# A change to a kernel

A Trainium2 kernel in raw Bass for eight cores. Each change is traced through the code before it is run; then its result is given, and at the end why.

## The inputs

From the reference program:

~~~python
kernel_name = 'mk_seq_postln_d1_jaxref_2048_fbcebd'
def setup_inputs(seed: int = 0):
    np.random.seed(seed)
    _w = jnp.asarray
    def _L0_attn_setup():
        import jax, jax.numpy as jnp
        import numpy as np
        D_MODEL = 2048
        N_HEADS = 16
        HEAD_DIM = D_MODEL // N_HEADS
        NEG_BIG = -1e+30
        key = jax.random.key(seed)
        ks = jax.random.split(key, 9)
        B, T = (2, 2048)
        s_in = 1.0 / np.sqrt(D_MODEL)
        s_hd = 1.0 / np.sqrt(D_MODEL)
        return {'q_input': jax.random.normal(ks[0], (B, T, D_MODEL), dtype=jnp.float32), 'Wq': jax.random.normal(ks[1], (D_MODEL, D_MODEL), dtype=jnp.float32) * s_in, 'bq': jnp.zeros((D_MODEL,), dtype=jnp.float32), 'Wk': jax.random.normal(ks[2], (HEAD_DIM, D_MODEL), dtype=jnp.float32) * s_in, 'bk': jnp.zeros((HEAD_DIM,), dtype=jnp.float32), 'Wv': jax.random.normal(ks[3], (HEAD_DIM, D_MODEL), dtype=jnp.float32) * s_in, 'bv': jnp.zeros((HEAD_DIM,), dtype=jnp.float32), 'Wo': jax.random.normal(ks[4], (D_MODEL, D_MODEL), dtype=jnp.float32) * s_hd, 'bo': jnp.zeros((D_MODEL,), dtype=jnp.float32)}
    _L0_attn_in = _L0_attn_setup()
    def _L0_ffn_setup():
        import jax, jax.numpy as jnp
        import numpy as np
        B, S, D, H = (4, 2048, 2048, 8192)
        def fwht(x):
            orig_shape = x.shape
            n = orig_shape[-1]
            x = x.reshape(-1, n)
            h = 1
            while h < n:
                xb = x.reshape(-1, n // (2 * h), 2, h)
                a = xb[:, :, 0, :]
                b = xb[:, :, 1, :]
                x = jnp.stack([a + b, a - b], axis=2).reshape(-1, n)
                h *= 2
            scale = jnp.asarray(1.0 / np.sqrt(n), dtype=x.dtype)
            return (x * scale).reshape(orig_shape)
        key = jax.random.key(seed)
        kx, k1, k2, k3 = jax.random.split(key, 4)
        x = jax.random.normal(kx, (B, S, D), dtype=jnp.float32)
        W1 = jax.random.normal(k1, (H, D), dtype=jnp.float32) * (1.0 / np.sqrt(D))
        W2 = jax.random.normal(k2, (D, H), dtype=jnp.float32) * (1.0 / np.sqrt(H))
        W3 = jax.random.normal(k3, (H, D), dtype=jnp.float32) * (1.0 / np.sqrt(D))
        return {'x': x, 'W1': W1, 'W2': W2, 'W3': W3}
    _L0_ffn_in = _L0_ffn_setup()
    _d = {
        "L0_attn_q_input": _L0_attn_in["q_input"],
        "L0_attn_Wq": _L0_attn_in["Wq"],
        "L0_attn_bq": _L0_attn_in["bq"],
        "L0_attn_Wk": _L0_attn_in["Wk"],
        "L0_attn_bk": _L0_attn_in["bk"],
        "L0_attn_Wv": _L0_attn_in["Wv"],
        "L0_attn_bv": _L0_attn_in["bv"],
        "L0_attn_Wo": _L0_attn_in["Wo"],
        "L0_attn_bo": _L0_attn_in["bo"],
        "L0_ffn_W1": _L0_ffn_in["W1"],
        "L0_ffn_W2": _L0_ffn_in["W2"],
        "L0_ffn_W3": _L0_ffn_in["W3"],
    }
    _x0 = _d["L0_attn_q_input"]
    _d["L0_attn_q_input"] = jax.random.normal(jax.random.fold_in(jax.random.key(seed), 1), (2, 4096, 2048), dtype=_x0.dtype)
    del _x0
    return _d
~~~

## The kernel

This version passes the check below. Parts that the changes do not touch are left out, as marked.

~~~python
import contextlib
import numpy as np
import ml_dtypes
import concourse.bass as bass
import concourse.mybir as mybir
from concourse.bass_utils import run_bass_kernel_spmd
F32 = mybir.dt.float32
BF16 = mybir.dt.bfloat16
U8 = mybir.dt.uint8
AF = mybir.ActivationFunctionType
AX = mybir.AxisListType
B, T, D, HN, HD, HF = 2, 4096, 2048, 16, 128, 8192
DC = D // 128
J = 8
NG = 4
SC = float(1.0 / np.sqrt(128.0))
FW = float(1.0 / np.sqrt(8192.0))
NEG = -1.0e30
EPS_LN = 1.0e-5
def build_program():
    nc = bass.Bass("TRN2", target_bir_lowering=False)
    XBT = nc.dram_tensor("XBT", [D, T], BF16, kind="ExternalInput")
    XTOWN = nc.dram_tensor("XTOWN", [128, DC * 1024], BF16, kind="ExternalInput")
    XOWN = nc.dram_tensor("XOWN", [1024, D], F32, kind="ExternalInput")
    WQS = nc.dram_tensor("WQS", [4, 128, 16 * 512], BF16, kind="ExternalInput")
    WKS = nc.dram_tensor("WKS", [128, DC * 128], BF16, kind="ExternalInput")
    WVS = nc.dram_tensor("WVS", [128, DC * 128], BF16, kind="ExternalInput")
    WOS = nc.dram_tensor("WOS", [4, 128, 16 * 512], BF16, kind="ExternalInput")
    W1S = nc.dram_tensor("W1S", [64, 128, DC * 128], BF16, kind="ExternalInput")
    W3S = nc.dram_tensor("W3S", [64, 128, DC * 128], BF16, kind="ExternalInput")
    W2T = nc.dram_tensor("W2T", [HF, D], BF16, kind="ExternalInput")
    BQC = nc.dram_tensor("BQC", [128, 16], F32, kind="ExternalInput")
    BKC = nc.dram_tensor("BKC", [128, 1], F32, kind="ExternalInput")
    BVC = nc.dram_tensor("BVC", [128, 1], F32, kind="ExternalInput")
    BOR = nc.dram_tensor("BOR", [1, D], F32, kind="ExternalInput")
    CONSTI = nc.dram_tensor("CONSTI", [128, 448], BF16, kind="ExternalInput")
    MASKI = nc.dram_tensor("MASKI", [128, 2048], F32, kind="ExternalInput")
    EPSI = nc.dram_tensor("EPSI", [128, 2], F32, kind="ExternalInput")
    OUT = nc.dram_tensor("OUT", [J, 128, D], F32, kind="ExternalOutput")
    W2P = nc.dram_tensor("W2P", [2, 64, 128, 1024], BF16)
    X1S = nc.dram_tensor("X1S", [J, 128, D], F32)
    stack = contextlib.ExitStack()
    with stack:
        ent = stack.enter_context
        def sem(name):
            return ent(nc.semaphore(name))
        GA = ent(nc.sbuf_tensor("GA", [128, 196608], U8))
        CB = ent(nc.sbuf_tensor("CB", [128, 448], BF16))
        BQ = ent(nc.sbuf_tensor("BQ", [128, 16], F32))
        BK = ent(nc.sbuf_tensor("BK", [128, 1], F32))
        BV = ent(nc.sbuf_tensor("BV", [128, 1], F32))
        BO2 = ent(nc.sbuf_tensor("BO2", [1, 2 * D], BF16))
        RR = ent(nc.sbuf_tensor("RR", [1, 1024], F32))
        RB2 = ent(nc.sbuf_tensor("RB2", [1, 1024], BF16))
        LNS = ent(nc.sbuf_tensor("LNS", [128, 64], F32))
        EPSB = ent(nc.sbuf_tensor("EPSB", [128, 2], F32))
        pb = [ent(nc.psum_tensor("pb%d" % i, [128, 512], F32)) for i in range(8)]
        dCB = sem("dCB")
        dMask = sem("dMask")
        dBQ = sem("dBQ")
        dEPS = sem("dEPS")
# ... lines 62 to 71 left out
        dP0in = [sem("dP0in%d" % i) for i in range(2)]
        dP0out = [sem("dP0out%d" % i) for i in range(2)]
        dWO = [sem("dWO%d" % i) for i in range(2)]
        dSpill = [sem("dSpill%d" % i) for i in range(2)]
        dW1 = [sem("dW1%d" % i) for i in range(2)]
        dW3 = [sem("dW3%d" % i) for i in range(2)]
        dW2 = [sem("dW2%d" % i) for i in range(4)]
        dX1 = [sem("dX1%d" % i) for i in range(2)]
        dOUT = [sem("dOUT%d" % i) for i in range(2)]
        tK = sem("tK")
        tV = sem("tV")
        tVT = sem("tVT")
        tP0 = sem("tP0")
        tQ = sem("tQ")
        tQK = sem("tQK")
        tRS = sem("tRS")
        tRB = sem("tRB")
        tO = sem("tO")
        tXT = sem("tXT")
        tG = sem("tG")
        tL = sem("tL")
        tH = sem("tH")
        tDtau = sem("tDtau")
        tDend = sem("tDend")
        vBOd = sem("vBOd")
        vBOc = sem("vBOc")
        vP0 = sem("vP0")
        vMask = sem("vMask")
        vPair = sem("vPair")
# ... lines 101 to 105 left out
        vAggr = sem("vAggr")
        vMR = sem("vMR")
        vNB = sem("vNB")
        vXC = sem("vXC")
        vHM = sem("vHM")
        vD = sem("vD")
        sK = sem("sK")
        sV = sem("sV")
        sVT = sem("sVT")
        sP0 = sem("sP0")
        sQ = sem("sQ")
        sE = sem("sE")
        sLn = sem("sLn")
        sRs = sem("sRs")
        sNM = sem("sNM")
        sXC = sem("sXC")
        sXT = sem("sXT")
        sSil = sem("sSil")
        sHid = sem("sHid")
        block = ent(nc.Block())
        GB = GA.bitcast(BF16)
        GF = GA.bitcast(F32)
        def vb(off, n):
            return GB[:, off // 2: off // 2 + n]
        def vf(off, n):
            return GF[:, off // 4: off // 4 + n]
        O_R = 0
        O_XTB = 0
        O_WQ = 0
        O_HID = 0
        O_KT = 65536
        O_VP = 73728
        O_MASK = 81920
        O_PB = 90112
        O_RECB = 98304
        O_VT = 102400
        O_P0 = 104448
        O_S1 = 104448
        O_KSQ = 120832
        O_B = 131072
        O_C = 163840
        R = vf(O_R, J * D)
# ... lines 148 to 153 left out
        qT = vb(O_B, DC * 1024)
        woB = [vb(O_B + i * 16384, 8192) for i in range(2)]
        x1T = vb(O_B, DC * 1024)
        S1g = vf(O_B, 4 * D)
        xTown = vb(O_C, DC * 1024)
        attnT = vb(O_C, DC * 1024)
        hid = vb(O_HID, 64 * 1024)
        S1 = [vf(O_S1 + i * 8192, 2048) for i in range(2)]
        p0_wi = [vb(O_P0 + k * 4096, 2048) for k in range(2)]
        p0_st = [vb(O_P0 + 8192 + k * 4096, 2048) for k in range(2)]
        wkB = vb(O_B, 2048)
        wvB = vb(O_B + 4096, 2048)
        xtb = [vb(O_XTB + i * 16384, 8192) for i in range(2)]
        wqb = [vb(O_WQ + i * 16384, 8192) for i in range(2)]
        x1tm = [vb(O_KSQ + i * 4096, 2048) for i in range(2)]
        w1b = [vb(O_C + i * 4096, 2048) for i in range(2)]
        w3b = [vb(O_C + 8192 + i * 4096, 2048) for i in range(2)]
        silu = [vf(O_C + 16384 + i * 4096, 1024) for i in range(2)]
        hbuf = [vb(O_C + 24576 + i * 2048, 1024) for i in range(2)]
        NW2 = 4
        w2pb = [vb(O_C + i * 2048, 1024) for i in range(NW2)]
        x1rl = [vf(O_C + 8192 + i * 4096, 1024) for i in range(2)]
        outst = [vf(O_C + 16384 + i * 8192, 2048) for i in range(2)]
        IDN = CB[:, 0:128]
        H128 = CB[:, 128:256]
        H64 = CB[0:64, 256:320]
        H64B = CB[64:128, 256:320]
        ONEC = CB[:, 320:321]
        ONER = CB[0:1, 320:448]
        NU = J * NG
        NP0 = 64
        P0U = 16
        def n_exp(k, g):
            return NG * 4 * (k * (k + 1) // 2) + g * 4 * (k + 1)
        N_EXP = n_exp(J, 0)
        E_SW = n_exp(P0U // NG, P0U % NG)
        def score_bank(n):
            return (0, 1)[n % 2] if n < E_SW else (0, 1, 6, 7)[(n - E_SW) % 4]
        def tensor(e):
            def mm(out, lhsT, rhs, start, stop, tp=None):
                if tp is None:
                    return e.matmul(out, lhsT, rhs, start=start, stop=stop,
                                    skip_group_check=True)
                return e.matmul(out, lhsT, rhs, start=start, stop=stop,
                                skip_group_check=True, tile_position=tp)
            def p0_step(j):
                if j >= NP0:
                    return
                wi = p0_wi[j % 2]
                e.wait_ge(dP0in[j % 2], 32 * (j // 2 + 1))
                for q4 in range(4):
                    ps = pb[6 + q4 % 2]
                    if q4 < 2:
                        if j > 0:
                            e.wait_ge(vP0 if j % 2 == 0 else sP0, 4 * ((j - 1) // 2) + q4 + 3)
                    else:
                        e.wait_ge(sP0 if j % 2 == 0 else vP0, 4 * (j // 2) + q4 - 1)
                    mm(ps[0:64, :], H64, wi[0:64, q4 * 512:q4 * 512 + 512], True, True, tp=(0, 0))
                    mm(ps[64:128, :], H64B, wi[64:128, q4 * 512:q4 * 512 + 512], True, True,
                       tp=(64, 64)).then_inc(tP0, 1)
# ... lines 214 to 265 left out
            pair = 0
            def rb(u):
                e.wait_ge(vRS, 4 * u + 2)
                if u > 0:
                    e.wait_ge(vRec, u)
                mm(pb[5][:], ONER, RB2[0:1, 0:512], True, False)
                e.wait_ge(vRS, 4 * u + 4)
                mm(pb[5][:], ONER, RB2[0:1, 512:1024], False, True).then_inc(tRB, 1)
            for k in range(J):
                for g in range(NG):
                    u = k * NG + g
                    ntile = 4 * (k + 1)
                    n0 = n_exp(k, g)
                    def av(it):
                        nn = n0 + it
                        if it == 0 and u >= 2:
# ... lines 282 to 318 left out
            for oc in range(4):
                sl = oc % 2
                e.wait_ge(dWO[sl], 16 * (oc // 2 + 1))
                for k in range(J):
# ... lines 323 to 326 left out
                    elif oc > 0:
                        e.wait_ge(vO, (oc - 1) * J + (k + 6 if k < 2 else k) + 1)
                    for h in range(HN):
                        mm(po[:], attnT[:, h * 1024 + k * 128:h * 1024 + k * 128 + 128],
                           woB[sl][:, h * 512:h * 512 + 512], h == 0, False)
                    mm(po[:], ONER, BO2[0:1, oc * 512:oc * 512 + 512], False, False)
                    mm(po[:], ONER, BO2[0:1, 2048 + oc * 512:2048 + oc * 512 + 512],
                       False, True).then_inc(tO, 1)
            for k in range(J):
                for c4 in range(4):
# ... lines 337 to 350 left out
                    m.then_inc(tXT, 1)
            def h128(tau):
                sl = tau % 2
                for th in range(2):
                    e.wait_ge(vHM, 2 * tau + th + 1)
                    mm(pb[4 * sl + th][:], H128, hbuf[sl][:, th * 512:th * 512 + 512],
                       True, True).then_inc(tH, 1)
            e.wait_ge(sXT, 4 * J)
            for tau in range(64):
# ... lines 360 to 362 left out
                for c in range(DC):
                    for th in range(2):
                        if c == 0 and tau >= 2:
                            e.wait_ge(sHid, 2 * (tau - 2) + th + 1)
                        m = mm(pb[base + th][:], w1b[sl][:, c * 128:c * 128 + 128],
                               x1T[:, c * 1024 + th * 512:c * 1024 + th * 512 + 512],
                               c == 0, c == DC - 1)
                        if c == DC - 1:
                            m.then_inc(tG, 1)
                e.wait_ge(dW3[sl], 16 * (tau // 2 + 1))
                for c in range(DC):
                    for th in range(2):
                        if c == 0 and tau >= 2:
                            e.wait_ge(vHM, 2 * (tau - 2) + th + 1)
                        m = mm(pb[base + 2 + th][:], w3b[sl][:, c * 128:c * 128 + 128],
                               x1T[:, c * 1024 + th * 512:c * 1024 + th * 512 + 512],
                               c == 0, c == DC - 1)
                        if c == DC - 1:
                            m.then_inc(tL, 1)
                if tau > 0:
                    h128(tau - 1)
            h128(63)
            e.wait_ge(sHid, 128)
            for tg in range(2):
                for dh in range(2):
                    ps_ = 2 * tg + dh
                    for tau in range(64):
                        t = ps_ * 64 + tau
                        e.wait_ge(dW2[t % NW2], 16 * (t // NW2 + 1))
                        for tt in range(4):
                            k = tg * 4 + tt
                            for th in range(2):
                                if tau == 0 and ps_ > 0:
                                    e.wait_ge(vD, 8 * (ps_ - 1) + 2 * tt + th + 1)
                                m = mm(pb[tt * 2 + th][:],
                                       hid[:, tau * 1024 + k * 128:tau * 1024 + k * 128 + 128],
                                       w2pb[t % NW2][:, th * 512:th * 512 + 512],
                                       tau == 0, tau == 63)
                            if tau == 63:
                                m.then_inc(tDend, 1)
                            elif tt == 3:
                                m.then_inc(tDtau, 1)
        def vector(e):
            def p0_step(j):
                if j >= NP0 or j % 2 == 0:
                    return
                for q4 in range(4):
                    e.wait_ge(tP0, 4 * j + q4 + 1)
                    if q4 == 0 and j >= 2:
                        e.wait_ge(dP0out[1], 32 * (j // 2))
                    e.tensor_copy(p0_st[1][:, q4 * 512:q4 * 512 + 512],
                                  pb[6 + q4 % 2][:]).then_inc(vP0, 1)
            e.wait_ge(dBOh, 16)
            for cc in range(4):
                sl = slice(cc * 512, cc * 512 + 512)
                e.wait_ge(dBOr, 16 * (cc + 1))
                if cc > 0:
                    e.wait_ge(vBOc, cc)
                e.tensor_sub(RR[0:1, 512:1024], RR[0:1, 0:512], BO2[0:1, sl]).then_inc(vBOd, 1)
                e.wait_ge(vBOd, cc + 1)
                e.tensor_copy(BO2[0:1, 2048 + cc * 512:2048 + cc * 512 + 512],
                              RR[0:1, 512:1024]).then_inc(vBOc, 1)
# ... lines 425 to 428 left out
            attn4 = attnT.rearrange("p (h x) -> p h x", x=1024)
            def fin(u):
                k, g = u // NG, u % NG
                e.wait_ge(tRB, u + 1)
                if u >= 2:
                    e.wait_ge(vAT, u - 1)
                e.reciprocal(recB[u % 2], pb[5][:]).then_inc(vRec, 1)
                e.wait_ge(vRec, u + 1)
                if u == 0:
                    e.wait_ge(tQ, 16)
                e.tensor_mul(attn4[:, 4 * g:4 * g + 4, k * 128:k * 128 + 128],
                             pb[2 + g % 2][:], recB[u % 2]).then_inc(vAT, 1)
            e.wait_ge(dMask, 16)
            e.wait_ge(vBOc, 4)
            for k in range(J):
                for g in range(NG):
                    u = k * NG + g
                    ntile = 4 * (k + 1)
                    n0 = n_exp(k, g)
                    def pair_of(it):
                        p = (n0 + it) // 2
                        e.wait_ge(sE, n0 + it + 1)
                        if p >= 2:
                            e.wait_ge(tRS, p - 1)
                        e.tensor_add(pbuf[6 + p % 2], pbuf[(n0 + it - 1) % 6],
                                     pbuf[(n0 + it) % 6]).then_inc(vPair, 1)
# ... lines 455 to 481 left out
            for oc in range(4):
                for k in range(J):
                    e.wait_ge(tO, oc * J + k + 1)
                    e.tensor_add(R[:, k * 2048 + oc * 512:k * 2048 + oc * 512 + 512],
                                 pb[k % 6][:],
                                 R[:, k * 2048 + oc * 512:k * 2048 + oc * 512 + 512]).then_inc(vO, 1)
            def stats(x, i):
                st = LNS[:, (i % 2) * 32:(i % 2) * 32 + 32]
                for cc in range(4):
                    e.bn_stats(st[:, cc * 6:cc * 6 + 6],
                               x[:, cc * 512:cc * 512 + 512]).then_inc(vBN, 1)
                e.wait_ge(vBN, 4 * i + 4)
                e.bn_aggr(st[:, 24:26], st[:, 0:24]).then_inc(vAggr, 1)
                e.wait_ge(sRs, i + 1)
                e.tensor_mul(st[:, 28:29], st[:, 24:25], st[:, 27:28]).then_inc(vMR, 1)
                e.wait_ge(vMR, i + 1)
                e.tensor_scalar_mul(st[:, 29:30], st[:, 28:29], -1.0).then_inc(vNB, 1)
            for k in range(J):
                e.wait_ge(vO, 3 * J + k + 1)
                if k >= 2:
                    e.wait_ge(sNM, k - 1)
                stats(R[:, k * 2048:k * 2048 + 2048], k)
                e.wait_ge(sNM, k + 1)
                if k >= 2:
                    e.wait_ge(tXT, 4 * (k - 1))
                e.tensor_copy(x1tm[k % 2][:, 1024:2048], S1[k % 2][:, 1024:2048]).then_inc(vXC, 1)
            for tau in range(64):
                sl = tau % 2
                for th in range(2):
                    if th == 0 and tau >= 2:
                        e.wait_ge(tH, 2 * (tau - 1))
                    e.wait_ge(sSil, 2 * tau + th + 1)
                    e.wait_ge(tL, 2 * tau + th + 1)
                    e.tensor_mul(hbuf[sl][:, th * 512:th * 512 + 512],
                                 silu[sl][:, th * 512:th * 512 + 512],
                                 pb[4 * sl + 2 + th][:]).then_inc(vHM, 1)
            for tg in range(2):
                for dh in range(2):
                    ps_ = 2 * tg + dh
                    for tt in range(4):
                        if tg == 1 and dh == 0:
                            e.wait_ge(sNM, J + tt + 1)
                        e.wait_ge(tDend, 4 * ps_ + tt + 1)
                        e.wait_ge(dX1[dh], 16 * (4 * tg + tt + 1))
                        for th in range(2):
                            o = tt * 2048 + dh * 1024 + th * 512
                            e.tensor_add(S1g[:, o:o + 512], pb[tt * 2 + th][:],
                                         x1rl[dh][:, th * 512:th * 512 + 512]).then_inc(vD, 1)
                for tt in range(4):
                    i = J + 4 * tg + tt
                    e.wait_ge(vD, 8 * (2 * tg + 1) + 2 * tt + 2)
                    e.wait_ge(sNM, i - 1)
                    stats(S1g[:, tt * 2048:tt * 2048 + 2048], i)
        def scalar(e):
            def p0_step(j):
                if j >= NP0 or j % 2 == 1:
                    return
                for q4 in range(4):
                    e.wait_ge(tP0, 4 * j + q4 + 1)
                    if q4 == 0 and j >= 2:
                        e.wait_ge(dP0out[0], 32 * (j // 2))
                    e.copy(p0_st[0][:, q4 * 512:q4 * 512 + 512],
                           pb[6 + q4 % 2][:]).then_inc(sP0, 1)
# ... lines 545 to 547 left out
            for blk in range(8):
                sl = blk % 2
                e.wait_ge(tK, blk + 1)
                e.activation(kT[:, blk * 512:blk * 512 + 512], pb[sl][:], AF.Identity,
                             bias=BK[:]).then_inc(sK, 1)
                e.wait_ge(tV, blk + 1)
                if blk >= 2:
                    e.wait_ge(tVT, 4 * (blk - 1))
                e.activation(vTs[sl], pb[2 + sl][:], AF.Identity, bias=BV[:]).then_inc(sV, 1)
                for st in range(4):
                    sig = blk * 4 + st
                    e.wait_ge(tVT, sig + 1)
                    e.copy(vP[:, sig * 128:sig * 128 + 128],
                           pb[4 + st % 2][:, 0:128]).then_inc(sVT, 1)
                p0_step(j0)
                p0_step(j0 + 1)
                j0 += 2
            e.wait_ge(dBQ, 16)
            for h in range(HN):
                bset = 0 if h % 2 == 0 else 2
                e.wait_ge(tQ, h + 1)
                for th in range(2):
                    e.activation(qT[:, h * 1024 + th * 512:h * 1024 + th * 512 + 512],
                                 pb[bset + th][:], AF.Identity, bias=BQ[:, h:h + 1]).then_inc(sQ, 1)
                p0_step(j0)
                j0 += 1
            nmask = 0
            for k in range(J):
                for g in range(NG):
                    ntile = 4 * (k + 1)
                    n0 = n_exp(k, g)
                    for it in range(ntile):
# ... lines 580 to 587 left out
                        e.activation(pbuf[nn % 6], pb[score_bank(nn)][:], AF.Exp,
                                     scale=SC).then_inc(sE, 1)
                    p0_step(j0)
                    p0_step(j0 + 1)
                    j0 += 2
            def rstd(i):
                st = LNS[:, (i % 2) * 32:(i % 2) * 32 + 32]
                e.wait_ge(vAggr, i + 1)
                e.activation(st[:, 26:27], st[:, 25:26], AF.Ln, bias=EPSB[:, 1:2]).then_inc(sLn, 1)
                e.wait_ge(sLn, i + 1)
                e.activation(st[:, 27:28], st[:, 26:27], AF.Exp, scale=-0.5).then_inc(sRs, 1)
                e.wait_ge(sRs, i + 1)
                e.wait_ge(vNB, i + 1)
                return st
            e.wait_ge(dEPS, 16)
            e.wait_ge(tO, 4 * J)
            e.wait_ge(dP0out[0], 32 * 32)
            e.wait_ge(dP0out[1], 32 * 32)
            for k in range(J):
# ... lines 607 to 611 left out
                e.activation(S1[k % 2], R[:, k * 2048:k * 2048 + 2048], AF.Identity,
                             bias=st[:, 29:30], scale=st[:, 27:28]).then_inc(sNM, 1)
                e.wait_ge(sNM, k + 1)
                if k >= 2:
                    e.wait_ge(tXT, 4 * (k - 1))
                e.copy(x1tm[k % 2][:, 0:1024], S1[k % 2][:, 0:1024]).then_inc(sXC, 1)
                for c4 in range(4):
# ... lines 619 to 621 left out
                    e.copy(dst, pb[4 + c4 % 2][:].rearrange("p (c x) -> p c x", x=128)).then_inc(sXT, 1)
            def hid_out(tau):
                sl = tau % 2
                for th in range(2):
                    e.wait_ge(tH, 2 * tau + th + 1)
                    e.activation(hid[:, tau * 1024 + th * 512:tau * 1024 + th * 512 + 512],
                                 pb[4 * sl + th][:], AF.Identity, scale=FW).then_inc(sHid, 1)
            for i in range(2):
                e.wait_ge(dSpill[i], 64)
            for tau in range(64):
                sl = tau % 2
                for th in range(2):
                    if th == 0 and tau > 0:
                        hid_out(tau - 1)
                    e.wait_ge(tG, 2 * tau + th + 1)
                    if th == 0 and tau >= 2:
                        e.wait_ge(vHM, 2 * (tau - 1))
                    e.activation(silu[sl][:, th * 512:th * 512 + 512], pb[4 * sl + th][:],
                                 AF.Silu).then_inc(sSil, 1)
            hid_out(63)
            for tg in range(2):
                for tt in range(4):
                    i = J + 4 * tg + tt
                    m = 4 * tg + tt
                    st = rstd(i)
                    if m >= 2:
                        e.wait_ge(dOUT[m % 2], 16 * (m // 2))
                    e.activation(outst[m % 2], S1g[:, tt * 2048:tt * 2048 + 2048], AF.Identity,
                                 bias=st[:, 29:30], scale=st[:, 27:28]).then_inc(sNM, 1)
        def gpsimd(e):
            srcs = W2T.rearrange("(a i) d -> i a d", i=128)
            def p0_step(j):
                if j >= NP0:
                    return
                wi = p0_wi[j % 2]
                if j >= 2:
                    e.wait_ge(tP0, 4 * (j - 1))
                e.dma_start(wi[0:64, :], srcs[2 * j]).then_inc(dP0in[j % 2], 16)
                e.dma_start(wi[64:128, :], srcs[2 * j + 1]).then_inc(dP0in[j % 2], 16)
# ... lines 661 to 689 left out
            for oc in range(4):
                sl = oc % 2
                if oc >= 2:
                    e.wait_ge(tO, J * (oc - 1))
                e.dma_start(woB[sl], WOS[oc]).then_inc(dWO[sl], 16)
            e.wait_ge(tO, 4 * J)
            for tau in range(64):
                sl = tau % 2
                if tau >= 2:
                    e.wait_ge(tG, 2 * (tau - 1))
                e.dma_start(w1b[sl], W1S[tau]).then_inc(dW1[sl], 16)
                if tau >= 2:
                    e.wait_ge(tL, 2 * (tau - 1))
                e.dma_start(w3b[sl], W3S[tau]).then_inc(dW3[sl], 16)
            e.wait_ge(vHM, 128)
            e.wait_ge(tH, 128)
            for tg in range(2):
                for dh in range(2):
                    for tt in range(4):
                        k = tg * 4 + tt
                        if k >= 1:
                            if tt > 0:
                                e.wait_ge(vD, 8 * (2 * tg + dh) + 2 * tt)
                            else:
                                e.wait_ge(vD, 8 * (2 * (tg - 1) + dh) + 8)
                        e.dma_start(x1rl[dh], X1S[k][:, dh * 1024:dh * 1024 + 1024]).then_inc(dX1[dh], 16)
                for tt in range(4):
                    m = 4 * tg + tt
                    e.wait_ge(sNM, J + m + 1)
                    e.dma_start(OUT[m], outst[m % 2]).then_inc(dOUT[m % 2], 16)
            for i in range(2):
                e.wait_ge(dOUT[i], 64)
        def sync(e):
            dsts = W2P.rearrange("a t i d -> i t a d", i=128)
            def p0_step(j):
                if j >= NP0:
                    return
                stb = p0_st[j % 2]
                sA = stb[0:64, :].rearrange("p (a d) -> p a d", a=2)
                sB = stb[64:128, :].rearrange("p (a d) -> p a d", a=2)
                e.wait_ge(sP0 if j % 2 == 0 else vP0, 4 * (j // 2) + 4)
                e.dma_start(dsts[2 * j], sA).then_inc(dP0out[j % 2], 16)
                e.dma_start(dsts[2 * j + 1], sB).then_inc(dP0out[j % 2], 16)
            e.dma_start(CB[:], CONSTI[:]).then_inc(dCB, 16)
            e.dma_start(maskP, MASKI[:]).then_inc(dMask, 16)
            e.dma_start(BQ[:], BQC[:]).then_inc(dBQ, 16)
            e.dma_start(EPSB[:], EPSI[:]).then_inc(dEPS, 16)
            e.dma_start(BK[:], BKC[:]).then_inc(dBK, 16)
            e.dma_start(BV[:], BVC[:]).then_inc(dBV, 16)
            for cc in range(4):
                if cc > 0:
                    e.wait_ge(vBOd, cc)
                e.dma_start(RR[0:1, 0:512], BOR[0:1, cc * 512:cc * 512 + 512]).then_inc(dBOr, 16)
            for j in range(32):
                p0_step(j)
            e.wait_ge(tQ, 16)
            e.dma_start(R.rearrange("p (j d) -> p j d", j=J),
                        XOWN.rearrange("(j p) d -> p j d", p=128)).then_inc(dR, 16)
            for j in range(32, NP0):
                p0_step(j)
            for k in range(J):
                e.wait_ge(sNM, k + 1)
                e.dma_start(X1S[k], S1[k % 2]).then_inc(dSpill[k % 2], 16)
            for i in range(2):
                e.wait_ge(dP0out[i], 32 * 32)
            e.wait_ge(vHM, 128)
            e.wait_ge(tH, 128)
            for t in range(256):
                if t >= NW2:
                    ps_, tau = (t - NW2) // 64, (t - NW2) % 64
                    if tau == 63:
                        e.wait_ge(tDend, 4 * (ps_ + 1))
                    else:
                        e.wait_ge(tDtau, 63 * ps_ + tau + 1)
                dh, tau = (t // 64) % 2, t % 64
                e.dma_start(w2pb[t % NW2], W2P[dh, tau]).then_inc(dW2[t % NW2], 16)
            for i in range(2):
                e.wait_ge(dOUT[i], 64)
        block.tensor(tensor)
        block.vector(vector)
        block.scalar(scalar)
        block.gpsimd(gpsimd)
        block.sync(sync)
    return nc
def _host_inputs(inputs):
    f32 = np.float32
# ... lines 776 to 787 left out
    C = np.ascontiguousarray
    bfc = ml_dtypes.bfloat16
    WQS = C(Wq.reshape(4, 512, 16, 128).transpose(0, 3, 2, 1)).reshape(4, 128, 16 * 512).astype(bfc)
    WOS = C(Wo.reshape(4, 512, 16, 128).transpose(0, 3, 2, 1)).reshape(4, 128, 16 * 512).astype(bfc)
    WKS = C(Wk.reshape(128, 16, 128).transpose(2, 1, 0)).reshape(128, 16 * 128).astype(bfc)
    WVS = C(Wv.reshape(128, 16, 128).transpose(2, 1, 0)).reshape(128, 16 * 128).astype(bfc)
# ... lines 794 to 801 left out
    CONST = np.zeros((128, 448), dtype=bf)
    CONST[:, 0:128] = np.eye(128, dtype=bf)
    def hadamard(n):
        M = np.array([[1.0]], dtype=np.float32)
        while M.shape[0] < n:
            M = np.block([[M, M], [M, -M]])
        return M
# ... lines 809 to 816 left out
    for core in range(8):
# ... lines 818 to 825 left out
        for q in range(4):
            m = np.where(q * 128 + sp >= r * 128 + tp, NEG, 0.0).astype(f32)
            maskP[:, q * 512:(q + 1) * 512] = np.tile(m, (1, 4))
# ... lines 829 to 836 left out
    return in_maps
def kernel(**inputs):
    in_maps = _host_inputs(inputs)
    nc = build_program()
    res = run_bass_kernel_spmd(nc, in_maps, core_ids=list(range(8)))
    out = np.empty((B, T, D), dtype=np.float32)
    for core in range(8):
        b, r = core // 4, core % 4
        o = np.asarray(res.results[core]["OUT"])
        for j in range(J):
            t0 = (4 * j + r) * 128
            out[b, t0:t0 + 128, :] = o[j]
    return out
~~~

## The check

Each version is built for the chip and then run in the instruction-level simulator with its race detector on. The run must end, and the outputs must be finite and agree with the reference within bounds. A version can fail by a data race, a semaphore race, a deadlock, NaN or inf, wrong values, a read of memory that it has not written, or a refusal by the build. The simulator fills memory that was never written with NaN and refuses most reads of bytes that still belong to an earlier tile.

## Change 1, to the kernel above

~~~diff
--- before.py
+++ after.py
@@ -3,6 +3,7 @@
 import ml_dtypes
 import concourse.bass as bass
 import concourse.mybir as mybir
+from concourse.alu_op_type import AluOpType as ALU
 from concourse.bass_utils import run_bass_kernel_spmd
 F32 = mybir.dt.float32
 BF16 = mybir.dt.bfloat16
@@ -52,7 +53,7 @@
         BO2 = ent(nc.sbuf_tensor("BO2", [1, 2 * D], BF16))
         RR = ent(nc.sbuf_tensor("RR", [1, 1024], F32))
         RB2 = ent(nc.sbuf_tensor("RB2", [1, 1024], BF16))
-        LNS = ent(nc.sbuf_tensor("LNS", [128, 64], F32))
+        LNS = ent(nc.sbuf_tensor("LNS", [128, 192], F32))
         EPSB = ent(nc.sbuf_tensor("EPSB", [128, 2], F32))
         pb = [ent(nc.psum_tensor("pb%d" % i, [128, 512], F32)) for i in range(8)]
         dCB = sem("dCB")
@@ -75,9 +76,9 @@
         dSpill = [sem("dSpill%d" % i) for i in range(2)]
         dW1 = [sem("dW1%d" % i) for i in range(2)]
         dW3 = [sem("dW3%d" % i) for i in range(2)]
-        dW2 = [sem("dW2%d" % i) for i in range(4)]
-        dX1 = [sem("dX1%d" % i) for i in range(2)]
-        dOUT = [sem("dOUT%d" % i) for i in range(2)]
+        dW2 = [sem("dW2%d" % i) for i in range(16)]
+        dX1 = [sem("dX1%d" % i) for i in range(4)]
+        dOUT = [sem("dOUT%d" % i) for i in range(4)]
         tK = sem("tK")
         tV = sem("tV")
         tVT = sem("tVT")
@@ -91,7 +92,7 @@
         tG = sem("tG")
         tL = sem("tL")
         tH = sem("tH")
-        tDtau = sem("tDtau")
+        tW2 = sem("tW2")
         tDend = sem("tDend")
         vBOd = sem("vBOd")
         vBOc = sem("vBOc")
@@ -109,6 +110,10 @@
         vXC = sem("vXC")
         vHM = sem("vHM")
         vD = sem("vD")
+        vBN2 = sem("vBN2")
+        vAggr2 = sem("vAggr2")
+        vNB2 = sem("vNB2")
+        vNM2 = sem("vNM2")
         sK = sem("sK")
         sV = sem("sV")
         sVT = sem("sVT")
@@ -122,6 +127,9 @@
         sXT = sem("sXT")
         sSil = sem("sSil")
         sHid = sem("sHid")
+        sLn2 = sem("sLn2")
+        sRs2 = sem("sRs2")
+        sNM2 = sem("sNM2")
         block = ent(nc.Block())
         GB = GA.bitcast(BF16)
         GF = GA.bitcast(F32)
@@ -170,10 +178,8 @@
         w3b = [vb(O_C + 8192 + i * 4096, 2048) for i in range(2)]
         silu = [vf(O_C + 16384 + i * 4096, 1024) for i in range(2)]
         hbuf = [vb(O_C + 24576 + i * 2048, 1024) for i in range(2)]
-        NW2 = 4
-        w2pb = [vb(O_C + i * 2048, 1024) for i in range(NW2)]
-        x1rl = [vf(O_C + 8192 + i * 4096, 1024) for i in range(2)]
-        outst = [vf(O_C + 16384 + i * 8192, 2048) for i in range(2)]
+        NW2 = 16
+        w2pb = [vb(O_C + (i * 2048 + 28672) % 32768, 1024) for i in range(NW2)]
         IDN = CB[:, 0:128]
         H128 = CB[:, 128:256]
         H64 = CB[0:64, 256:320]
@@ -189,6 +195,8 @@
         E_SW = n_exp(P0U // NG, P0U % NG)
         def score_bank(n):
             return (0, 1)[n % 2] if n < E_SW else (0, 1, 6, 7)[(n - E_SW) % 4]
+        def ends(ps_):
+            return 8 if ps_ == 3 else 4
         def tensor(e):
             def mm(out, lhsT, rhs, start, stop, tp=None):
                 if tp is None:
@@ -369,6 +377,8 @@
                                c == 0, c == DC - 1)
                         if c == DC - 1:
                             m.then_inc(tG, 1)
+                if tau > 0:
+                    h128(tau - 1)
                 e.wait_ge(dW3[sl], 16 * (tau // 2 + 1))
                 for c in range(DC):
                     for th in range(2):
@@ -379,29 +389,38 @@
                                c == 0, c == DC - 1)
                         if c == DC - 1:
                             m.then_inc(tL, 1)
-                if tau > 0:
-                    h128(tau - 1)
-            h128(63)
-            e.wait_ge(sHid, 128)
-            for tg in range(2):
-                for dh in range(2):
-                    ps_ = 2 * tg + dh
-                    for tau in range(64):
-                        t = ps_ * 64 + tau
-                        e.wait_ge(dW2[t % NW2], 16 * (t // NW2 + 1))
-                        for tt in range(4):
-                            k = tg * 4 + tt
-                            for th in range(2):
-                                if tau == 0 and ps_ > 0:
-                                    e.wait_ge(vD, 8 * (ps_ - 1) + 2 * tt + th + 1)
-                                m = mm(pb[tt * 2 + th][:],
-                                       hid[:, tau * 1024 + k * 128:tau * 1024 + k * 128 + 128],
-                                       w2pb[t % NW2][:, th * 512:th * 512 + 512],
-                                       tau == 0, tau == 63)
-                            if tau == 63:
-                                m.then_inc(tDend, 1)
-                            elif tt == 3:
-                                m.then_inc(tDtau, 1)
+            def down(ps_, tau, tt, last):
+                tg, dh = ps_ // 2, ps_ % 2
+                t = ps_ * 64 + tau
+                k = tg * 4 + tt
+                e.wait_ge(dW2[t % NW2], 16 * (t // NW2 + 1))
+                for th in range(2):
+                    if tau == 0 and ps_ > 0:
+                        e.wait_ge(vD, 8 * (ps_ - 1) + 2 * tt + th + 1)
+                    m = mm(pb[tt * 2 + th][:],
+                           hid[:, tau * 1024 + k * 128:tau * 1024 + k * 128 + 128],
+                           w2pb[t % NW2][:, th * 512:th * 512 + 512],
+                           tau == 0, tau == 63)
+                if last:
+                    m.then_inc(tW2, 1)
+                elif tau == 63:
+                    m.then_inc(tDend, 1)
+            e.wait_ge(sHid, 126)
+            e.wait_ge(vHM, 126)
+            for ps_ in range(4):
+                for tt in (0, 1, 3, 2) if ps_ == 0 else (0, 1, 2, 3):
+                    if ps_ == 0 and tt == 3:
+                        h128(63)
+                    if ps_ == 0 and tt == 2:
+                        e.wait_ge(sHid, 128)
+                    for tau in range(4):
+                        down(ps_, tau, tt, tt == (2 if ps_ == 0 else 3))
+                for tau in range(4, 64 - ends(ps_)):
+                    for tt in range(4):
+                        down(ps_, tau, tt, tt == 3)
+                for tt in range(4):
+                    for tau in range(64 - ends(ps_), 64):
+                        down(ps_, tau, tt, tt == 3)
         def vector(e):
             def p0_step(j):
                 if j >= NP0 or j % 2 == 0:
@@ -515,23 +534,53 @@
                     e.tensor_mul(hbuf[sl][:, th * 512:th * 512 + 512],
                                  silu[sl][:, th * 512:th * 512 + 512],
                                  pb[4 * sl + 2 + th][:]).then_inc(vHM, 1)
-            for tg in range(2):
-                for dh in range(2):
-                    ps_ = 2 * tg + dh
+            def row_stats(tt):
+                return LNS[:, 64 + tt * 32:64 + tt * 32 + 32]
+            def residual(ps_, tt):
+                tg, dh = ps_ // 2, ps_ % 2
+                if tt < 3:
+                    e.wait_ge(tDend, 3 * ps_ + tt + 1)
+                else:
+                    e.wait_ge(tW2, 64 * (ps_ + 1))
+                e.wait_ge(dX1[tt], 16 * (tg + 1))
+                for th in range(2):
+                    o = tt * 2048 + dh * 1024 + th * 512
+                    e.tensor_add(S1g[:, o:o + 512], pb[tt * 2 + th][:],
+                                 S1g[:, o:o + 512]).then_inc(vD, 1)
+            def half_stats(ps_, tt):
+                dh = ps_ % 2
+                if ps_ == 2:
+                    e.wait_ge(sRs2, tt + 1)
+                for th in range(2):
+                    cc = 2 * dh + th
+                    o = tt * 2048 + cc * 512
+                    e.wait_ge(vD, 8 * ps_ + 2 * tt + th + 1)
+                    e.bn_stats(row_stats(tt)[:, cc * 6:cc * 6 + 6], S1g[:, o:o + 512]).then_inc(vBN2, 1)
+            def normalise(tg, tt):
+                i = 4 * tg + tt
+                st = row_stats(tt)
+                x = S1g[:, tt * 2048 + 1024:tt * 2048 + 2048]
+                e.wait_ge(vBN2, 16 * tg + 8 + 2 * tt + 2)
+                e.bn_aggr(st[:, 24:26], st[:, 0:24]).then_inc(vAggr2, 1)
+                e.wait_ge(sRs2, i + 1)
+                e.wait_ge(vAggr2, i + 1)
+                e.tensor_scalar(st[:, 28:29], st[:, 24:25], st[:, 27:28], -1.0,
+                                op0=ALU.mult, op1=ALU.mult).then_inc(vNB2, 1)
+                e.tensor_scalar(x, x, st[:, 24:25], st[:, 27:28],
+                                op0=ALU.subtract, op1=ALU.mult).then_inc(vNM2, 1)
+            for ps_ in range(4):
+                if ps_ < 3:
                     for tt in range(4):
-                        if tg == 1 and dh == 0:
-                            e.wait_ge(sNM, J + tt + 1)
-                        e.wait_ge(tDend, 4 * ps_ + tt + 1)
-                        e.wait_ge(dX1[dh], 16 * (4 * tg + tt + 1))
-                        for th in range(2):
-                            o = tt * 2048 + dh * 1024 + th * 512
-                            e.tensor_add(S1g[:, o:o + 512], pb[tt * 2 + th][:],
-                                         x1rl[dh][:, th * 512:th * 512 + 512]).then_inc(vD, 1)
-                for tt in range(4):
-                    i = J + 4 * tg + tt
-                    e.wait_ge(vD, 8 * (2 * tg + 1) + 2 * tt + 2)
-                    e.wait_ge(sNM, i - 1)
-                    stats(S1g[:, tt * 2048:tt * 2048 + 2048], i)
+                        residual(ps_, tt)
+                    for tt in range(4):
+                        half_stats(ps_, tt)
+                        if ps_ == 1:
+                            normalise(0, tt)
+                else:
+                    for tt in range(4):
+                        residual(ps_, tt)
+                        half_stats(ps_, tt)
+                        normalise(1, tt)
         def scalar(e):
             def p0_step(j):
                 if j >= NP0 or j % 2 == 1:
@@ -631,23 +680,26 @@
             for tau in range(64):
                 sl = tau % 2
                 for th in range(2):
-                    if th == 0 and tau > 0:
-                        hid_out(tau - 1)
                     e.wait_ge(tG, 2 * tau + th + 1)
                     if th == 0 and tau >= 2:
                         e.wait_ge(vHM, 2 * (tau - 1))
                     e.activation(silu[sl][:, th * 512:th * 512 + 512], pb[4 * sl + th][:],
                                  AF.Silu).then_inc(sSil, 1)
+                if tau > 0:
+                    hid_out(tau - 1)
             hid_out(63)
-            for tg in range(2):
-                for tt in range(4):
-                    i = J + 4 * tg + tt
-                    m = 4 * tg + tt
-                    st = rstd(i)
-                    if m >= 2:
-                        e.wait_ge(dOUT[m % 2], 16 * (m // 2))
-                    e.activation(outst[m % 2], S1g[:, tt * 2048:tt * 2048 + 2048], AF.Identity,
-                                 bias=st[:, 29:30], scale=st[:, 27:28]).then_inc(sNM, 1)
+            for i in range(J):
+                tt = i % 4
+                st = LNS[:, 64 + tt * 32:64 + tt * 32 + 32]
+                x = S1g[:, tt * 2048:tt * 2048 + 1024]
+                e.wait_ge(vAggr2, i + 1)
+                e.activation(st[:, 26:27], st[:, 25:26], AF.Ln, bias=EPSB[:, 1:2]).then_inc(sLn2, 1)
+                e.wait_ge(sLn2, i + 1)
+                e.activation(st[:, 27:28], st[:, 26:27], AF.Exp, scale=-0.5).then_inc(sRs2, 1)
+                e.wait_ge(sRs2, i + 1)
+                e.wait_ge(vNB2, i + 1)
+                e.activation(x, x, AF.Identity, bias=st[:, 28:29],
+                             scale=st[:, 27:28]).then_inc(sNM2, 1)
         def gpsimd(e):
             srcs = W2T.rearrange("(a i) d -> i a d", i=128)
             def p0_step(j):
@@ -701,24 +753,22 @@
                 if tau >= 2:
                     e.wait_ge(tL, 2 * (tau - 1))
                 e.dma_start(w3b[sl], W3S[tau]).then_inc(dW3[sl], 16)
-            e.wait_ge(vHM, 128)
-            e.wait_ge(tH, 128)
-            for tg in range(2):
-                for dh in range(2):
-                    for tt in range(4):
-                        k = tg * 4 + tt
-                        if k >= 1:
-                            if tt > 0:
-                                e.wait_ge(vD, 8 * (2 * tg + dh) + 2 * tt)
-                            else:
-                                e.wait_ge(vD, 8 * (2 * (tg - 1) + dh) + 8)
-                        e.dma_start(x1rl[dh], X1S[k][:, dh * 1024:dh * 1024 + 1024]).then_inc(dX1[dh], 16)
-                for tt in range(4):
-                    m = 4 * tg + tt
-                    e.wait_ge(sNM, J + m + 1)
-                    e.dma_start(OUT[m], outst[m % 2]).then_inc(dOUT[m % 2], 16)
-            for i in range(2):
-                e.wait_ge(dOUT[i], 64)
+            e.wait_ge(tL, 128)
+            for tt in range(4):
+                e.dma_start(S1g[:, tt * 2048:tt * 2048 + 2048], X1S[tt]).then_inc(dX1[tt], 16)
+            for tt in range(4):
+                e.wait_ge(sNM2, tt + 1)
+                e.wait_ge(vNM2, tt + 1)
+                e.dma_start(OUT[tt], S1g[:, tt * 2048:tt * 2048 + 2048]).then_inc(dOUT[tt], 16)
+            for tt in range(4):
+                e.wait_ge(dOUT[tt], 16)
+                e.dma_start(S1g[:, tt * 2048:tt * 2048 + 2048], X1S[4 + tt]).then_inc(dX1[tt], 16)
+            for tt in range(4):
+                e.wait_ge(sNM2, 4 + tt + 1)
+                e.dma_start(OUT[4 + tt][:, 0:1024],
+                            S1g[:, tt * 2048:tt * 2048 + 1024]).then_inc(dOUT[tt], 16)
+            for tt in range(4):
+                e.wait_ge(dOUT[tt], 48)
         def sync(e):
             dsts = W2P.rearrange("a t i d -> i t a d", i=128)
             def p0_step(j):
@@ -752,19 +802,30 @@
                 e.dma_start(X1S[k], S1[k % 2]).then_inc(dSpill[k % 2], 16)
             for i in range(2):
                 e.wait_ge(dP0out[i], 32 * 32)
-            e.wait_ge(vHM, 128)
-            e.wait_ge(tH, 128)
             for t in range(256):
+                if t == 0:
+                    e.wait_ge(tO, 4 * J)
+                if t == 2:
+                    e.wait_ge(tG, 126)
+                if t == 4:
+                    e.wait_ge(tL, 126)
+                if t == 6:
+                    e.wait_ge(tG, 128)
+                if t == 8:
+                    e.wait_ge(tL, 128)
+                if t == 10:
+                    e.wait_ge(vHM, 128)
+                if t == 14:
+                    e.wait_ge(tH, 128)
                 if t >= NW2:
-                    ps_, tau = (t - NW2) // 64, (t - NW2) % 64
-                    if tau == 63:
-                        e.wait_ge(tDend, 4 * (ps_ + 1))
-                    else:
-                        e.wait_ge(tDtau, 63 * ps_ + tau + 1)
-                dh, tau = (t // 64) % 2, t % 64
-                e.dma_start(w2pb[t % NW2], W2P[dh, tau]).then_inc(dW2[t % NW2], 16)
-            for i in range(2):
-                e.wait_ge(dOUT[i], 64)
+                    e.wait_ge(tW2, t - NW2 + 1)
+                e.dma_start(w2pb[t % NW2], W2P[(t // 64) % 2, t % 64]).then_inc(dW2[t % NW2], 16)
+            for tt in range(4):
+                e.wait_ge(vNM2, 4 + tt + 1)
+                e.dma_start(OUT[4 + tt][:, 1024:2048],
+                            S1g[:, tt * 2048 + 1024:tt * 2048 + 2048]).then_inc(dOUT[tt], 16)
+            for tt in range(4):
+                e.wait_ge(dOUT[tt], 48)
         block.tensor(tensor)
         block.vector(vector)
         block.scalar(scalar)
~~~

### Trace

1. Hunks, in order.
 - ALU import; `LNS` grows from 64 to 192 columns; `dW2` has 16 semaphores, `dX1` and `dOUT` 4 each; `tW2` replaces `tDtau`; `vBN2`, `vAggr2`, `vNB2`, `vNM2`, `sLn2`, `sRs2`, `sNM2` are new.
 - `w2pb` becomes 16 slots at `O_C + (i * 2048 + 28672) % 32768`; `x1rl` and `outst` go away; `ends` is added.
 - tensor: `h128(tau-1)` moves between gate and linear matmuls; the down projection becomes `down`, with tt order (0, 1, 3, 2) at the start of pass 0.
 - vector: residual in place in `S1g`, then `half_stats` and `normalise`.
 - scalar: `hid_out(tau-1)` moves after both silus; the tail normalises the left half of each row.
 - gpsimd: `X1S` rows are loaded straight into `S1g`, and outputs are stored from it.
 - sync: staged waits at t = 0, 2, 4, 6, 8, 10, 14, then `tW2`; right-half stores of the second group.

2. Space: LNS adds 128 × 4 = 512 bytes per partition. `S1g` is 131072..163840, and the O_C region is 163840..196608, the end of GA. Nothing new passes the end.

3. Moved `h128`. At tau=1 the gate matmuls use banks 4,5; `h128(0)` then waits for vHM 1 and 2 and writes banks 0,1. vHM 2 needs sSil 2 and tL 2, both produced from tau 0. So the silu reads of banks 0,1 are over before the overwrite. Can the engines block each other? Gate of tau=2 waits sHid 1, 2; scalar gives these after silu(1) and tH 1, 2, and `h128(0)` stands before that gate in PE order. Silu(2) waits vHM 2. No cycle; at tau=63 the same holds with `h128(62)` before the linear matmuls.

4. Start of pass 0. `e.wait_ge(sHid, 126)` frees banks 0,1 (hid_out(62)); `e.wait_ge(vHM, 126)` frees banks 2,3 (linear of 62). Tiles tt=0,1 use banks 0..3. Then `h128(63)` waits vHM 127, 128, which ends the vector reads of banks 6,7, and writes 4,5. tt=3 uses 6,7. tt=2 waits sHid 128, after the scalar reads of 4,5. Reads of `hid` for tau 0..3 are covered by sHid 126; tau 63 is read only after 128. This closes.

5. Counts of `tW2`. Pass 0: 4 increments at tt=2, 56 for tau 4..59 at tt=3, 4 at the end: 64. Pass 3: 4 + 52 + 8 = 64. `tDend` gets 3 per pass (tt 0..2), matching `3 * ps_ + tt + 1`, while tt=3 waits `64 * (ps_ + 1)`. In pass 0's first block tt=2 is the last reader, so it is the right place. The 8-step end block needs at most 8 of 16 slots live, so no starvation: t=16 waits tW2 ≥ 1, and the first four slots do not depend on t=14's tH 128.

6. Slots of `w2pb` as byte offsets in O_C:
 - i=0,1: 28672, 30720 (unused in the FFN phase)
 - i=2,3: 0, 2048, which is `w1b[0]` (0..4096)
 - i=4,5: 4096, 6144, which is `w1b[1]` (4096..8192)
 - i=6,7: 8192, 10240, `w3b[0]`
 - i=8,9: 12288, 14336, `w3b[1]`
 - i=10..13: 16384..24576, both silu buffers
 - i=14,15: 24576..28672, both hbufs.
 
7. Which wait guards each? t=0: tO 32 ends the reads of `attnT`, which covered all of O_C. t=2: tG 126 means gates 0..62 are complete; `w1b[0]` is last read by tau 62. Good. t=8: tL 128 covers `w3b[1]`. t=10: vHM 128 covers silu. t=14: tH 128 covers hbuf.

8. t=4 and 5: does anything end the reads of `w1b[1]`? Its last user is tau=63 (sl = 1 in gpsimd: `e.dma_start(w1b[sl], W1S[tau])`, issued after tG ≥ 124). The gate matmuls of tau 63 read `w1b[sl]` and reach tG 127, 128 only on their last chunk. The sync engine at t=4 has met tO 32, tG 126 and `e.wait_ge(tL, 126)`. tL 126 is the last linear matmul of tau 62, which precedes all of tau 63's gate matmuls in PE order. The wait that would cover them, `e.wait_ge(tG, 128)`, stands only at t == 6, after both DMAs are issued.

9. Could a hidden order close it? The lines at the head of the tau loop in tensor are left out, but they act on PE, not on sync; sync's printed waits decide when it issues t=4. Its earlier waits (sNM, dP0out) are older still. `t >= NW2` is false for 4 and 5. So the DMAs of `W2P[0, 4]` and `W2P[0, 5]` into bytes 4096..8192 are unordered against tau 63's 32 gate matmuls. The Trainium skill's TensorE page gives about 216 ns for an isolated N=512 matmul, so these last several microseconds from about the moment tL reaches 126, while a DMA's fixed cost is about 2 µs: the write falls among the reads. It is also unordered with the completion of tau 63's own `w1b[1]` load as far as sync's waits go; the skill's DMA page says issue or queue does not order two DMAs.

10. t=6,7 wait tG 128, later than the tL 126 that `w3b[0]` needs. No fault there.

11. Remaining tail. gpsimd's tL 128 ends all x1T reads before `S1g` is loaded; tL 128 follows vHM and sSil, and scalar waited dSpill 64 before silu, so `X1S` is written. Reloads wait dOUT[tt] 16, which follows sNM2 and vNM2. `half_stats` for pass 2 waits sRs2 before rewriting statistics columns; normalise's counts 10..16 and 26..32 match vBN2. The [128,1] operands of `tensor_scalar` have waits sRs2 and vAggr2. Scalar's bias waits vNB2. Normalised x = (x − mean)·rstd on vector equals rstd·x − mean·rstd on scalar. Final dOUT 48 = three stores per slot. These close.

12. Forecast: the first fault is the overwrite of `w1b[1]` by w2 slots 4 and 5, with no ordering line on any schedule; the race detector should report it. Wrong values could follow, but the race is met first.

Verdict before the run: it fails with a data race (chance of passing: 3 in 100).

### Result

The version failed with a data race.

~~~text
RaceCondition: Single-core race (core 0)
WRITE(GA) without proper synchronization with prior op READ(GA) which is PE instruction #7678, but this WRITE is only synchronized with PE instructions through #7676. The current op is SDMA packets on HWDGE queue of SP (qSPDynamicHW) engines 0,1,2,3,4,5,6,7,8,9,10,11,12,13,14,15 (#151 on engine 0).
Prior Instruction I-10297 :  PE Matmult out=[dt.float32@pb5_set:[[512, 128], [1, 512]]] in=[dt.bfloat16@GA_set+66048:[[98304, 128], [1, 512]], dt.bfloat16@GA_set+83968:[[98304, 128], [1, 128]]] start_tensor_calc=True stop_tensor_calc=False tile_size=(128, 128) tile_position=(0, 0) 
Current Instruction I-19860 :  SP DMACopy out=[dt.bfloat16@GA_set+83968:[[98304, 128], [1, 1024]]] in=[dt.bfloat16@W2P_set+524288:[[1024, 128], [1, 1024]]] queue=qSPDynamicHW mode=Copy oob_is_err=True cce_op=AluOpType.bypass single_packet=False ant_dge_precooked=True  update:S[dW24]+=16
~~~

## Trying a fix

Step 8 found this fault: element 83968 is byte 167936, `w1b[1]`; #7678 writes pb5 in tau 63's gates, while the DMA into `dW2[4]` is ordered through #7676. A repair needs tG 128 before t=4; the two waits' places are swapped, since tL 126 suffices for `w3b[0]`.

~~~diff
--- before.py
+++ after.py
@@ -809,7 +809,7 @@
                     e.wait_ge(tG, 126)
                 if t == 4:
+                    e.wait_ge(tG, 128)
+                if t == 6:
                     e.wait_ge(tL, 126)
-                if t == 6:
-                    e.wait_ge(tG, 128)
                 if t == 8:
                     e.wait_ge(tL, 128)
~~~

tG 128 comes after the last gate matmul of tau 63, so slots 4 and 5 are written after every read of `w1b[1]`; tL 126 still guards `w3b[0]`. No cycle arises: tau 63's gates need no w2 slot, and PE needs slot 4 only later. No count or space changes. The other staged waits match their buffers. What remains is a fault in the rewritten tail that this race hid, though its counts recompute correctly. Chance of passing: 88 in 100.

The patched version stopped with an error in the simulator.

~~~text
RuntimeError: Attempt to update semaphore #148 dOUT0 but it's being used by a software dma
~~~

### A second try, on top of the first

The race on `w1b[1]` is not reported any more; an error that it hid now shows. The message says that `dOUT0`, semaphore #148, is updated although a software DMA uses it. gpsimd's stores `OUT[tt]` and `OUT[4 + tt][:, 0:1024]` are SWDGE, as the Trainium skill's DMA page has it, and raise `dOUT[tt]`. The change made sync's right-half stores, which are HWDGE, raise the same `dOUT[tt]`; 16 + 16 + 16 is the 48 that both engines await. Before the change only gpsimd raised `dOUT`. A repair must give sync's four stores a counter of their own: `dOUTR`, 4 × 16 = 64, awaited by sync, while gpsimd awaits 32 per slot. Moving these stores to gpsimd would also do, but would undo the split. No other printed semaphore is raised by DMAs of both engines.

~~~diff
--- before.py
+++ after.py
@@ -80,4 +80,5 @@
         dX1 = [sem("dX1%d" % i) for i in range(4)]
         dOUT = [sem("dOUT%d" % i) for i in range(4)]
+        dOUTR = sem("dOUTR")
         tK = sem("tK")
         tV = sem("tV")
@@ -769,5 +770,5 @@
                             S1g[:, tt * 2048:tt * 2048 + 1024]).then_inc(dOUT[tt], 16)
             for tt in range(4):
-                e.wait_ge(dOUT[tt], 48)
+                e.wait_ge(dOUT[tt], 32)
         def sync(e):
             dsts = W2P.rearrange("a t i d -> i t a d", i=128)
@@ -824,7 +825,6 @@
                 e.wait_ge(vNM2, 4 + tt + 1)
                 e.dma_start(OUT[4 + tt][:, 1024:2048],
-                            S1g[:, tt * 2048 + 1024:tt * 2048 + 2048]).then_inc(dOUT[tt], 16)
-            for tt in range(4):
-                e.wait_ge(dOUT[tt], 48)
+                            S1g[:, tt * 2048 + 1024:tt * 2048 + 2048]).then_inc(dOUTR, 16)
+            e.wait_ge(dOUTR, 64)
         block.tensor(tensor)
         block.vector(vector)
~~~

Each counter is now raised by one kind of DMA. The reload wait `dOUT[tt]` ≥ 16 stays; the second store brings it to 32, and `dOUTR` reaches exactly 64, so both engines end. One semaphore more stays under the 256 on the core, of which some are reserved. The four stores share `dOUTR`, but only their total is awaited. What is left to go wrong is the last stretch after the error, or the values, neither of which the run has yet shown. Chance of passing: 90 in 100.

The patched version passed the check.

The run confirms both cures: no race shows on `w1b[1]`, `dOUTR` ends the refusal, and the outputs agree. The patched version was not run on a chip. "A repair needs tG 128 before t=4" is too strong: a slot order that puts `w1b[1]` behind t=6 would do. In the first try, `dW2[4]` is the semaphore that the DMA raises; the bytes go into `w2pb[4]`. Slots 4 and 5 are now ordered after tau 63's gates, and the lack of that order was the race; tL 126 at t=6 now orders nothing further.

## Why change 1 failed

A DMA write into a reused buffer needs a wait that covers the last read of those bytes by another engine. The message and sync's waits decide this. The previous kernel had that cover: it waited `vHM` 128 and `tH` 128 before any w2 load.

A chip would be exposed too (not run): at step 9's figures, 32 matmuls of about 216 ns take about 6.9 µs, against about 2 µs of fixed cost for a DMA.

The second rule comes from the simulator's refusal: a semaphore that a software DMA uses may not also be raised by a DMA of the other kind. That the counts add up does not help. The message does not name the updating instruction; sync's stores are the only printed DMAs of the other kind that raise `dOUT`. That a chip would fail on the shared counter is not shown.

The trace in hindsight. The forecast was right, by the true cause. Step 8 decided it, and step 6 supplied the byte map. The result settles the question in step 9 about the left-out lines at the head of the tensor loop: they do not order sync's DMA. Step 11 closed the `dOUT` count at 48, and the arithmetic holds, but its "These close" does not: the first try's run was refused because stores of gpsimd and of sync raise the same semaphore.

To carry over. When a prefetch ring is laid over buffers of the preceding phase with staged waits, map each slot to bytes and check that the wait before its DMA covers the last reader of those bytes, with even and odd buffers taken separately. When stores are split between engines, check who raises each semaphore as well as its total.
